# A change to a kernel

A Trainium2 kernel in raw Bass. Each change is traced through the code before it is run; then its result is given, and at the end why.

## The inputs

From the reference program:

~~~python
kernel_name = 'mk_xattn_ffn_d4_seqx_r8_16f22b'
~~~

The reference program's inputs, by name, type and shape:

~~~text
x: float32 [32, 128, 128]
ctx_1024: float32 [32, 128, 128]
mask_BxS2_ff1: float32 [32, 128]
mask_1x1xSxS2_bk0: bool [1, 1, 128, 128]
L0_xattn_Wq: float32 [128, 128]
L0_xattn_bq: float32 [128]
L0_xattn_Wk: float32 [128, 128]
L0_xattn_bk: float32 [128]
L0_xattn_Wv: float32 [128, 128]
L0_xattn_bv: float32 [128]
L0_xattn_Wo: float32 [128, 128]
L0_xattn_bo: float32 [128]
L0_ffn_gate_W: float32 [8, 128]
L0_ffn_expert_W: float32 [8, 128, 128]
L0_ffn_out_W: float32 [128, 128]
L1_xattn_wq: float32 [128, 128]
L1_xattn_wk: float32 [128, 128]
L1_xattn_wv: float32 [128, 128]
L1_xattn_ln_gamma: float32 [128]
L1_xattn_ln_beta: float32 [128]
L1_xattn_dense_w: float32 [128, 128]
L1_xattn_dense_b: float32 [128]
L1_ffn_Wg: float32 [8, 128]
L1_ffn_W1: float32 [8, 128, 512]
L1_ffn_b1: float32 [8, 512]
L1_ffn_W2: float32 [8, 512, 128]
L1_ffn_b2: float32 [8, 128]
L2_xattn_W_q: float32 [128, 128]
L2_xattn_b_q: float32 [128]
L2_xattn_W_k: float32 [128, 128]
L2_xattn_b_k: float32 [128]
L2_xattn_W_v: float32 [128, 128]
L2_xattn_b_v: float32 [128]
L2_xattn_W_o: float32 [128, 128]
L2_xattn_b_o: float32 [128]
L2_ffn_centroid: float32 [8, 128]
L2_ffn_Wg: float32 [8, 128, 342]
L2_ffn_bg: float32 [8, 342]
L2_ffn_W1: float32 [8, 128, 342]
L2_ffn_b1: float32 [8, 342]
L2_ffn_W2: float32 [8, 342, 128]
L2_ffn_b2: float32 [8, 128]
L3_xattn_Wq: float32 [1024, 128]
L3_xattn_bq: float32 [1024]
L3_xattn_Wk: float32 [1024, 128]
L3_xattn_bk: float32 [1024]
L3_xattn_Wv: float32 [1024, 128]
L3_xattn_bv: float32 [1024]
L3_xattn_Wo: float32 [128, 1024]
L3_xattn_bo: float32 [128]
L3_ffn_gate_w: float32 [8, 128]
L3_ffn_We: float32 [8, 128, 128]
~~~

## The kernel

This version passes the check below. Parts that the changes do not touch are left out, as marked.

~~~python
from contextlib import ExitStack
import concourse.bass as bass
from concourse import mybir
F32 = mybir.dt.float32
BF16 = mybir.dt.bfloat16
U8 = mybir.dt.uint8
I32 = mybir.dt.int32
ALU = mybir.AluOpType
ACT = mybir.ActivationFunctionType
AX = mybir.AxisListType
P = 128
B = 32
G = 4
NG = B // G
# ... lines 15 to 42 left out
def program(nc, t, out):
    ctx = ExitStack()
    with ctx:
# ... lines 46 to 696 left out
        def linear_attention(phase):
# ... lines 698 to 829 left out
                                              att[g % 2][:, j, :].rearrange("p (h e) -> p h e", h=H)[:, :, 4 * c + e],
                                              ident[:])
                        mm.then_inc(s["ring_ready"], 1)
                def regroup(g):
                    dst = ring_take(pe, ("attT", g))
                    for j in range(G):
                        for c in range(2):
                            ring_copied(pe, ("swap", g, j, c))
                        pe.nop(nofuse=True)
                        for k in range(DH):
                            mm = pe.transpose(dst[:, j * P + k * H:j * P + (k + 1) * H], swap[0:H, j, k, :],
                                              ident[0:H, 0:H])
                    mm.then_inc(s["ring_ready"], 1)
                def output(g):
                    dst = ring_take(pe, ("y", g))
                    pe.matmul(dst, ones[0:1, :], gb[0:1, 2, :].unsqueeze(1).broadcast_to([1, G, P]),
                              start=True, stop=False, skip_group_check=True)
                    ring_copied(pe, ("attT", g))
                    for j in range(G):
                        mm = pe.matmul(dst[:, j * P:(j + 1) * P], attT[:, j * P:(j + 1) * P], w[:, 3, :],
                                       start=False, stop=True, skip_group_check=True)
                    mm.then_inc(s["ring_ready"], 1)
                pe.wait_ge(s["masks_ready"], 1)
                for i in range(-2, NG + 1):
                    if 0 <= i + 1 < NG:
                        if i + 1 == 0:
                            pe.wait_ge(ww_in, 16 * LOADS)
                        project(i + 1)
                    if 0 <= i < NG:
                        turn_q(i)
                    if 0 <= i - 1 < NG:
                        lift(i - 1, 0)
                        lift(i - 1, 1)
                    if 0 <= i < NG:
                        keys_values(i)
                    if 0 <= i - 1 < NG:
                        lift(i - 1, 2)
                        lift(i - 1, 3)
                    if 0 <= i < NG:
                        attend(i)
                    if 0 <= i - 1 < NG:
                        regroup(i - 1)
                    if 0 <= i + 2 < NG:
                        turn(i + 2)
                    if 0 <= i - 1 < NG:
                        output(i - 1)
                barrier(pe, phase)
            def scalar(act):
                def keep_turn(g):
                    src = ring_read(act, ("turn", g))
                    if g >= 1:
                        act.wait_ge(s["proj_ready"], 3 * (g - 1) + 1)
                    act.activation(xnT, src, ACT.Copy).then_inc(emptied(("turn", g)), 1)
                def normed(g):
                    act.wait_ge(s["rs_ready"], g + 1)
                    for i, src in enumerate((Q, K, V)):
                        for j in range(G):
                            c = i * G + j
                            mm = act.activation(proj[g % 2][i][:, j, :], src[:, j * P:(j + 1) * P], ACT.Identity,
                                                bias=nm[g % 2][:, c:c + 1], scale=rs[g % 2][:, c:c + 1])
                        mm.then_inc(s["proj_free"], 1)
                def keep_q(g):
                    src = ring_read(act, ("q", g))
                    act.activation(qT[g % 2], src, ACT.Relu, bias=gcol[:, 1:2], scale=gcol[:, 0:1]
                                   ).then_inc(emptied(("q", g)), 1)
                def keep_swap(g, j, c):
                    src = ring_read(act, ("swap", g, j, c))
                    act.activation(swapped(j, c), src[0:H, :].rearrange("p (e n) -> p e n", e=4), ACT.Copy
                                   ).then_inc(emptied(("swap", g, j, c)), 1)
                def keep_attT(g):
                    src = ring_read(act, ("attT", g))
                    act.activation(attT.rearrange("p (j h k) -> p j k h", j=G, h=H),
                                   src.rearrange("p (j k h) -> p j k h", j=G, h=H), ACT.Copy
                                   ).then_inc(emptied(("attT", g)), 1)
                def normed_y(g):
                    act.wait_ge(s["yrs_ready"], g + 1)
                    src = ring_read(act, ("y", g))
                    for j in range(G):
                        mm = act.activation(y[g % 2][:, j, :], src[:, j * P:(j + 1) * P], ACT.Identity,
                                            bias=nmy[g % 2][:, j:j + 1], scale=rsy[g % 2][:, j:j + 1])
# ... lines 910 to 921 stand in the diff
                    if 0 <= i - 1 < NG:
                        keep_attT(i - 1)
                    if 0 <= i + 2 < NG:
                        keep_turn(i + 2)
                barrier(act, phase)
            def vector(dve):
                def normed(g):
                    if g >= 1:
                        ring_read(dve, ("turn", g - 1))
                    for j in range(G):
                        n = g * G + j
                        mm = dve.tensor_scalar(xn[:, j, :], x[:, n, :], mean[:, n:n + 1], rstd[:, n:n + 1],
                                               ALU.subtract, ALU.mult)
                    mm.then_inc(s["xn_ready"], 1)
                def moments(g):
                    for i, src in enumerate((Q, K, V)):
                        dve.wait_ge(s["proj_ready"], 3 * g + i + 1)
                        for j in range(G):
                            dve.bn_stats(bn[:, i * G + j, :], src[:, j * P:(j + 1) * P])
                    dve.drain()
                    for c in range(3 * G):
                        dve.bn_aggr(agg[g % 2][:, c, :], bn[:, c, :])
                    dve.drain()
                    dve.tensor_scalar(ve[g % 2], agg[g % 2][:, :, 1], EPS_1, None, ALU.add).then_inc(s["var_ready"], 1)
                def finish_k(g):
                    dve.wait_ge(s["kg_ready"], g + 1)
                    k = proj[g % 2][1]
                    dve.tensor_scalar(k, k, 0.0, EPS_K, ALU.max, ALU.add).then_inc(s["k_final"], 1)
                def finish_q(g):
                    ring_copied(dve, ("q", g))
                    dve.tensor_scalar(qT[g % 2], qT[g % 2], EPS_K, None, ALU.add).then_inc(s["qT_ready"], 1)
                def keep_swap(g, j, c):
                    src = ring_read(dve, ("swap", g, j, c))
                    dve.tensor_copy(swapped(j, c), src[0:H, :].rearrange("p (e n) -> p e n", e=4)
                                    ).then_inc(emptied(("swap", g, j, c)), 1)
                def mask_kv(g):
                    for c in range(2):
                        src = ring_read(dve, ("kv", g, c))
                        dve.tensor_tensor(kvx[g % 2][:, 2 * c:2 * c + 2, :],
                                          src[:, 0:2 * KW].rearrange("p (a k) -> p a k", a=2),
                                          block_mask.unsqueeze(1).broadcast_to([P, 2, KW]), ALU.mult
                                          ).then_inc(emptied(("kv", g, c)), 1)
                    dve.drain().then_inc(s["kv_masked"], 1)
                def normalise(g):
                    views = []
                    for c in range(2):
                        src = ring_read(dve, ("att", g, c))
                        views.append(src[:, 0:2 * KW].rearrange("p (a k) -> p a k", a=2))
                        dve.tensor_scalar(den[:, 2 * c:2 * c + 2, :], views[c][:, :, P:KW], EPS_K, None, ALU.add)
                    dve.drain()
                    dve.reciprocal(den, den)
                    dve.drain()
                    for c in range(2):
                        for a in range(2):
                            j = 2 * c + a
                            mm = dve.tensor_tensor(att[g % 2][:, j, :].rearrange("p (h e) -> p h e", h=H),
                                                   views[c][:, a, 0:P].rearrange("p (h e) -> p h e", h=H),
                                                   den[:, j, :].unsqueeze(2).broadcast_to([P, H, DH]), ALU.mult)
                        mm.then_inc(emptied(("att", g, c)), 1)
                    dve.drain().then_inc(s["att_normed"], 1)
                def moments_y(g):
                    src = ring_read(dve, ("y", g))
                    for j in range(G):
                        dve.bn_stats(bny[:, j, :], src[:, j * P:(j + 1) * P])
                    dve.drain()
                    for j in range(G):
                        dve.bn_aggr(aggy[g % 2][:, j, :], bny[:, j, :])
                    dve.drain()
                    dve.tensor_scalar(vey[g % 2], aggy[g % 2][:, :, 1], EPS_1, None, ALU.add
                                      ).then_inc(s["yvar_ready"], 1)
                def residual(g):
                    dve.wait_ge(s["yg_ready"], g + 1)
                    dve.wait_ge(s["xb_ready"], g + 1)
                    dve.tensor_tensor(x[:, g * G:(g + 1) * G, :], xb[g % 2], y[g % 2], ALU.add).then_inc(s["x_done"], 1)
                    dve.drain()
                    stats_of(dve, g * G, bnx, aggx).then_inc(s["stats_ready"], 1)
                normed(0)
                for i in range(-2, NG + 2):
                    if 0 <= i - 2 < NG:
                        moments_y(i - 2)
                    if 0 <= i + 1 < NG:
                        moments(i + 1)
                    if 0 <= i < NG:
                        finish_k(i)
                        finish_q(i)
                    if 0 <= i - 1 < NG:
                        keep_swap(i - 1, 1, 1)
                    if 0 <= i < NG:
                        mask_kv(i)
                    if 0 <= i - 1 < NG:
                        keep_swap(i - 1, 3, 1)
                    if 1 <= i + 2 < NG:
                        normed(i + 2)
                    if 0 <= i < NG:
                        normalise(i)
                    if 0 <= i - 2 < NG:
                        residual(i - 2)
                barrier(dve, phase)
            def gpsimd(pool):
                def scales(g):
                    pool.wait_ge(s["var_ready"], g + 1)
                    pool.tensor_tensor(rs[g % 2], ve[g % 2], half, ALU.pow)
                    pool.drain()
                    pool.tensor_tensor(nm[g % 2], agg[g % 2][:, :, 0], rs[g % 2], ALU.mult)
                    pool.drain()
                    pool.tensor_scalar(nm[g % 2], nm[g % 2], -1.0, None, ALU.mult).then_inc(s["rs_ready"], 1)
                def affine(g):
                    k, v = proj[g % 2][1:3]
                    em_g, em2_g = (e[:, g * G:(g + 1) * G] for e in (em, em2))
                    pool.wait_ge(s["proj_free"], 3 * g + 2)
                    pool.tensor_tensor(k, k, bc(gb[:, 0, :]), ALU.mult)
                    pool.drain()
                    pool.tensor_tensor(k, k, bc(gb[:, 1, :]), ALU.add).then_inc(s["kg_ready"], 1)
                    pool.wait_ge(s["proj_free"], 3 * g + 3)
                    pool.tensor_tensor(v, v, bc(gb[:, 0, :]), ALU.mult)
                    pool.drain()
                    pool.tensor_tensor(v, v, bc(gb[:, 1, :]), ALU.add)
                    if g >= 2:
                        pool.wait_ge(s["kv_masked"], g - 1)
                    pool.tensor_copy(v_wide[g % 2][:, :, P:KW], em_g.unsqueeze(2).broadcast_to([P, G, H]))
                    pool.drain()
                    pool.tensor_tensor(v_wide[g % 2][:, :, 0:P], v, em2_g.unsqueeze(2).broadcast_to([P, G, P]),
                                       ALU.mult).then_inc(s["v_ready"], 1)
                def scales_y(g):
                    pool.wait_ge(s["yvar_ready"], g + 1)
                    pool.tensor_tensor(rsy[g % 2], vey[g % 2], neg_half[:], ALU.pow)
                    pool.drain()
                    pool.tensor_tensor(nmy[g % 2], aggy[g % 2][:, :, 0], rsy[g % 2], ALU.mult)
                    pool.drain()
                    pool.tensor_scalar(nmy[g % 2], nmy[g % 2], -1.0, None, ALU.mult).then_inc(s["yrs_ready"], 1)
                def affine_y(g):
                    ring_copied(pool, ("y", g))
                    pool.tensor_tensor(y[g % 2], y[g % 2], bc(gb[:, 0, :]), ALU.mult).then_inc(s["yg_ready"], 1)
                def shifted(g):
                    if g >= 2:
                        pool.wait_ge(s["x_done"], g - 1)
                    pool.tensor_tensor(xb[g % 2], x[:, g * G:(g + 1) * G, :], bc(gb[:, 1, :]), ALU.add
                                       ).then_inc(s["xb_ready"], 1)
                pool.memset(half, -0.5)
                pool.memset(ones, 1.0)
                for view, n, wide in ((block_mask[:, 0:P], H, DH), (block_mask[:, P:KW], H, 1)):
                    pool.memset(view, 1.0)
                    pool.drain()
                    v3 = view.rearrange("p (h e) -> p h e", e=wide)
                    pool.affine_select(out=v3, in_=v3, compare_op=ALU.is_ge, fill=0.0, base=0,
                                       pattern=[[-DH, n], [0, wide]], channel_multiplier=1)
                    pool.drain()
                    pool.affine_select(out=v3, in_=v3, compare_op=ALU.is_ge, fill=0.0, base=DH - 1,
                                       pattern=[[DH, n], [0, wide]], channel_multiplier=-1)
                pool.drain().then_inc(s["masks_ready"], 1)
                pool.wait_ge(ww_in, 16 * LOADS)
                pool.tensor_tensor(em2, em, em, ALU.mult)
# ... lines 1074 to 1084 stand in the diff
                        pool.wait_ge(s["stats_ready"], i - 1)
                        rstd_of(pool, (i - 2) * G)
                clear_twins(pool)
                barrier(pool, phase)
            return sync, tensor, scalar, vector, gpsimd
        def expert_choice(phase):
            s = {n: sem(f"{n}_f1") for n in (
                "xn_ready", "tr_ready", "xnT_ready", "logits_ready", "shifted_ready", "exp_ready", "gates_ready",
                "gT_ready", "sel_ready", "selT_ready", "selT_copied", "pos_ready",
                "xg_ready", "oh_ready", "pg_ready", "ga_ready", "ga_evac", "pt_ready", "pt_evac", "h_ready",
                "h_evac", "w2_ready", "o2_evac", "y_ready", "x_done", "stats_ready")}
            K, F = 64, 512
            FB = F // P
            arena.restart()
            xn = [arena.take([G, P]) for _ in range(2)]
            xnT = [arena.take([W]) for _ in range(2)]
            lg = arena.take([B, E])
            gate_of = arena.take([B, E])
            top, total = arena.take([B]), arena.take([B])
            work = arena.take([2, P])
            best = arena.take([2, E])
            sel, selT = arena.take([2, P]), arena.take([2, P])
            slot = arena.take([B, E])
            iota = arena.take([K])
            upper = arena.take([P])
            onehot = [arena.take([E, K]) for _ in range(2)]
            weighted = [arena.take([E, K]) for _ in range(2)]
            weightedT = [arena.take([G, E // 2, P]) for _ in range(2)]
            exT = [arena.take([E, G * K]) for _ in range(2)]
            h1T = [arena.take([FB, G * K]) for _ in range(4)]
            out2 = arena.take([E // 2, G, P])
            b1c = arena.take([E, FB])
            b2p = arena.take([E // 2, P])
            bn, agg = arena.take([G, 6]), arena.take([G, 2])
            w1 = wide[:, 0:E * F].rearrange("p (e f) -> p e f", e=E)
            w2 = wide[:, E * F:2 * E * F].rearrange("p (e b m) -> p e b m", e=E, b=FB)
            def sync(sp):
                sp.dma_start(b1c, t["b1_1"]).then_inc(fw_in[1], 16)
                for e in range(E):
                    row = t["b2_1"][e].rearrange("(a n) -> a n", a=1)
                    sp.dma_start(b2p[K * (e % 2):K * (e % 2) + K, e // 2, :], row.broadcast_to([K, P])).then_inc(fw_in[1], 16)
                barrier(sp, phase)
            def tensor(pe):
                def turn(g, u):
                    pe.wait_ge(s["xn_ready"], g + 1)
                    for j in range(G):
                        mm = pe.transpose(bank[u][:, j * P:(j + 1) * P], xn[u][:, j, :], ident[:])
                    mm.then_inc(s["tr_ready"], 1)
                def prep(g, u, j, first=False):
                    pe.wait_ge(s["oh_ready"], G * g + j + 1)
                    if j == 0:
                        if not first:
                            pe.wait_ge(s["x_done"], g)
                    if not (first and j == 0):
                        pe.wait_ge(s["ga_evac"], G * g + j)
                    pe.matmul(bank[0][:], xn[u][:, j, :], onehot[j % 2].rearrange("p e k -> p (e k)"),
                              start=True, stop=True).then_inc(s["ga_ready"], 1)
                    pe.wait_ge(s["pg_ready"], G * g + j + 1)
                    if not (first and j == 0):
                        pe.wait_ge(s["pt_evac"], G * g + j)
                    for k in range(E // 2):
                        mm = pe.transpose(bank[1][:, k * P:(k + 1) * P],
                                          weighted[j % 2][:, 2 * k:2 * k + 2, :].rearrange("p e k -> p (e k)"), ident[:])
                    mm.then_inc(s["pt_ready"], 1)
                pe.wait_ge(fw_in[1], 16 * fw_loads[1])
                turn(0, 0)
                def logits(g, u, last):
                    if not last:
                        turn(g + 1, 1 - u)
                    pe.wait_ge(s["xnT_ready"], g + 1)
                    for j in range(G):
                        mm = pe.matmul(bank[2 + u][:, j * E:(j + 1) * E], xnT[u][:, j * P:(j + 1) * P], gates[1][:],
                                       start=True, stop=True)
                    mm.then_inc(s["logits_ready"], 1)
                loop(pe, logits)
                pe.wait_ge(s["gates_ready"], 1)
                for k in range(2):
                    mm = pe.transpose(bank[4][:, k * P:(k + 1) * P],
                                      gate_of[:, 16 * k:16 * k + 16, :].rearrange("p b e -> p (b e)"), ident[:])
                mm.then_inc(s["gT_ready"], 1)
                pe.wait_ge(s["sel_ready"], 1)
                for k in range(2):
                    mm = pe.transpose(bank[5][:, k * P:(k + 1) * P], sel[:, k, :], ident[:])
                mm.then_inc(s["selT_ready"], 1)
                pe.wait_ge(s["selT_copied"], 1)
# ... lines 1170 to 2021 left out
~~~

## The check

Each version is built for the chip and then run in the instruction-level simulator with its race detector on. The run must end, and the outputs must be finite and agree with the reference within bounds. A version can fail by a data race, a semaphore race, a deadlock, NaN or inf, wrong values, a read of memory that it has not written, or a refusal by the build. The simulator fills memory that was never written with NaN and refuses most reads of bytes that still belong to an earlier tile.

## Change 1, to the kernel above

~~~diff
--- before.py
+++ after.py
@@ -910,12 +910,15 @@
                     mm.then_inc(emptied(("y", g)), 1)
                 act.wait_ge(ww_in, 16 * LOADS)
                 for i in range(-2, NG + 2):
-                    if 0 <= i - 2 < NG:
-                        normed_y(i - 2)
                     if 0 <= i < NG:
                         keep_q(i)
                     if 0 <= i - 1 < NG:
-                        for j, c in ((0, 0), (0, 1), (1, 0), (2, 0), (2, 1), (3, 0)):
+                        for j, c in ((0, 0), (0, 1), (1, 0)):
+                            keep_swap(i - 1, j, c)
+                    if 0 <= i - 2 < NG:
+                        normed_y(i - 2)
+                    if 0 <= i - 1 < NG:
+                        for j, c in ((2, 0), (2, 1), (3, 0)):
                             keep_swap(i - 1, j, c)
                     if 0 <= i + 1 < NG:
                         normed(i + 1)
@@ -1074,11 +1077,12 @@
                 for i in range(-2, NG + 2):
                     if 0 <= i - 2 < NG:
                         scales_y(i - 2)
-                        affine_y(i - 2)
                     if 0 <= i + 1 < NG:
                         scales(i + 1)
                     if 0 <= i < NG:
                         shifted(i)
+                    if 0 <= i - 2 < NG:
+                        affine_y(i - 2)
                     if 0 <= i + 1 < NG:
                         affine(i + 1)
                     if 0 <= i - 2 < NG:
~~~

### Trace

1. The hunks, in order.
 - ACT loop: `normed_y(i - 2)` moves from the head of the trip to between swap copies (1,0) and (2,0). It touches `y[g % 2]`, `nmy`, `rsy`, the ring bank of `("y", g)` and its `emptied` semaphore. The swap list is split 3 + 3 with the same members.
 - Pool loop: `affine_y(i - 2)` moves from directly after `scales_y(i - 2)` to after `scales(i + 1)` and `shifted(i)`. It touches `y[g % 2]` and `yg_ready`; the calls it now follows use `var_ready`, `rs_ready`, `x_done`, `xb[g % 2]` and `xb_ready`.

2. Swap list of hunk 1. Before: (0,0), (0,1), (1,0), (2,0), (2,1), (3,0). After: the same six in the same order, and DVE still takes (1,1) and (3,1). The guard `0 <= i - 1 < NG` stands on both halves. No copy is lost or doubled.

3. Does the later `normed_y` starve the ring? PE takes after `output(i - 2)` in trip i-1: q(i), swap 00, 01, 10, 11 of group i-1, and so on. Q, K and V are each read 512 F32 columns wide, one 2 KiB bank apiece, so at most five of the eight banks remain for the ring. With five, the bank of y(i-2) is wanted again at the fifth take, swap (1,1). ACT now empties y straight after copying (1,0), the fourth take, so that order works out. The ring depth and the bodies of `ring_take` and `lift` are left out, so this stays conditional. At i = 9 no swaps exist (i-1 = 8 is not < 8) and `normed_y(7)` runs alone.

4. Does `normed_y(i - 2)` still get its inputs? It waits `yrs_ready >= g + 1`, incremented at the end of `scales_y`, which stays first in Pool's trip. `scales_y` needs `yvar_ready` from `moments_y(i - 2)`, the first call of DVE's trip. Neither needs ACT's swap copies of trip i. For group 0 this is i = 2: `yrs_ready >= 1`, met by `scales_y(0)` after `moments_y(0)`. This closes.

5. Hunk 2, the first moved-over wait: can `scales(i + 1)` run before `affine_y(i - 2)`? At i = 2 it waits `var_ready >= 4`, from `moments(3)`, DVE trip 2, right after `moments_y(0)`. That needs `proj_ready` up to 12 from `project(3)`, PE's first call of trip 2. Its xnT comes from `keep_turn(3)` in ACT trip 1. Nothing printed in that chain asks for `yg_ready >= 1`: `residual(0)` is the first DVE call to do so, and it stands at the end of trip 2. The wait is satisfiable as far as the printed lines show.

6. The second moved-over wait: `shifted(i)`. Trips -2 and -1 skip it. At i = 0 and 1, `if g >= 2` is false, so there is no wait, and `affine_y` is not called either. At i = 2: `pool.wait_ge(s["x_done"], g - 1)` becomes `x_done >= 1`. Who supplies the 1? The printed increment of `x_done` in this phase is in `residual(g)`: `dve.tensor_tensor(x[...], xb[g % 2], y[g % 2], ALU.add).then_inc(s["x_done"], 1)`. The first is `residual(0)`, at the end of DVE trip 2.

7. What does `residual(0)` wait for? `dve.wait_ge(s["yg_ready"], g + 1)`, that is `yg_ready >= 1`. The increment is in `affine_y(0)`: `pool.tensor_tensor(y[g % 2], ...).then_inc(s["yg_ready"], 1)`. In the changed Pool trip 2 the order is `scales_y(0)`, `scales(3)`, `shifted(2)`, `affine_y(0)`. Pool stands at `x_done >= 1` in `shifted(2)` and cannot issue `affine_y(0)`; DVE stands at `yg_ready >= 1` in `residual(0)`. Each needs the other, a closed cycle.

8. Could the old order have carried the same cycle? There `affine_y(0)` preceded `shifted(2)`; it waits `ring_copied(pool, ("y", 0))`, met by ACT's `normed_y(0)`. Then `yg_ready` = 1, `residual(0)` runs (`xb_ready >= 1` came from `shifted(0)`), `x_done` = 1, and `shifted(2)` proceeds. The cycle is created by the move alone. The Trainium skill's big-picture page says each engine has its own instruction stream and engines synchronise only through semaphores, so nothing lets Pool step over the blocked wait.

9. Remaining hazards. `y[0]` is next written by `normed_y(2)` at i = 4, beyond the stall. At i = 2, `affine_y(0)` would still follow the ACT write through `ring_copied`. `xb[0]` is rewritten by `shifted(2)` only after the `x_done` wait, so it stays guarded. No race from the moved calls appears before trip 2 ends.

10. Weighing. The ACT move looks sound up to the unseen ring depth. The Pool move puts the increment that `residual(i - 2)` needs behind a wait that only `residual(i - 2)` can meet, on every schedule, first at i = 2. The expected result is that Pool and DVE block for ever, with PE and ACT soon behind, so the forecast is a deadlock.

Verdict before the run: it deadlocks (chance of passing: 2 in 100).

### Result

The version deadlocked.

~~~text
DeadlockException: Deadlock detected!
simulate(): machine quiescent with 16 timeline(s) still parked — deadlock:
  Core 0: PL waits for DVE, DVE waits for PL.
  The program has branches, so an instruction said to be still to come may never run.
  Core 0: PL is stuck at I-21837 (TensorTensor, kernel.py:1061): x_done_1 (Sem175) is 0 and must be >= 1. DVE I-17116 (TensorTensor, kernel.py:998) would add 1, but comes 1 instruction after I-17115, where DVE is stuck; 7 more instructions would add to it.
  Core 0: DVE is stuck at I-17115 (EventSemaphore, just before kernel.py:998): yg_ready_1 (Sem173) is 0 and must be >= 1. PL I-21839 (TensorTensor, kernel.py:1057) would add 1, but comes 1 instruction after I-21837, where 
~~~

## Trying a fix

Step 7 found this fault: PL's `x_done_1`, 0 against 1, is the wait in `shifted(2)`; DVE's `yg_ready_1`, 0 against 1, is `residual(0)`'s. The message is cut after I-21837. With the waits as they stand, a repair must issue `affine_y(i - 2)` before `shifted(i)`; it can stay behind `scales(i + 1)`.

~~~diff
--- before.py
+++ after.py
@@ -1080,8 +1080,8 @@
                     if 0 <= i + 1 < NG:
                         scales(i + 1)
+                    if 0 <= i - 2 < NG:
+                        affine_y(i - 2)
                     if 0 <= i < NG:
                         shifted(i)
-                    if 0 <= i - 2 < NG:
-                        affine_y(i - 2)
                     if 0 <= i + 1 < NG:
                         affine(i + 1)
~~~

`affine_y(0)` can now raise `yg_ready` before Pool waits for `x_done`, so `residual(0)` can answer `shifted(2)`. `scales(3)` still comes first, but its `var_ready` chain needs no `affine_y(0)`. The remaining risk is the ACT move: with fewer than five ring banks, swap (1,0) would need y's bank before ACT empties it. Three banks for Q, K and V likely leave five, so a pass is likely. Chance of passing: 87 in 100.

The patched version passed the check.

The pass confirms that the cycle between Pool and DVE is gone, though the patched version was not run on a chip. It is a cure that adds no wait: one pair of calls swaps places. It gives up only the move of `affine_y` behind `shifted(i)`; the move behind `scales(i + 1)` and the later `normed_y` stay. The forecast's count of ring banks rests on left-out lines, and the pass does not prove it.

## Why change 1 failed

The deciding rule comes from the code and the message: a wait must not precede, on its own queue, the increment that its producer needs. Before the change, `affine_y(i - 2)` stood directly after `scales_y(i - 2)`, ahead of `shifted(i)`, and that order alone protected these lines. A chip would hang too (not run): the Trainium skill's page on hangs lists an unsatisfiable set of semaphore waits as a cause.

The trace in hindsight. Steps 6 and 7 decided it, and the message confirmed both. Step 8 rightly found the old order free of the cycle. Step 3 rested on the left-out ring depth and the left-out bodies of `ring_take` and `lift`. The patched version keeps the moved `normed_y`, so its order is settled for the simulator, though the figure of five banks is not. Step 5 left open whether `scales(3)` gets through; Pool reaching `shifted(2)`, which comes after it, shows that it does.

To carry over. When a call on an engine's queue is moved later, list the waits of every call it now follows, and check that none of them depends, directly or through other engines, on an increment that the moved call has yet to make. An increment that an earlier trip has already made does no harm. In a software-pipelined loop, start at the first trip where both guards hold and the conditional wait is active.
